# A change to a kernel

A Trainium2 kernel in raw Bass for eight cores. Each change is traced through the code before it is run; then its result is given, and at the end why.

## The inputs

The reference program's inputs, by name, type and shape, before any split over the cores:

~~~text
x: float32 [8, 64, 256, 4]
x_txt: int32 [8, 77]
L0_tok_Wq_w: float32 [64, 64]
L0_tok_Wq_b: float32 [64]
L0_tok_Wk_w: float32 [64, 64]
L0_tok_Wk_b: float32 [64]
L0_tok_Wv_w: float32 [64, 64]
L0_tok_Wv_b: float32 [64]
L0_tok_w_bias: float32 [256, 256]
L0_tok_out_w: float32 [256, 256]
L0_tok_out_b: float32 [256]
L0_tok_ln_g: float32 [256]
L0_tok_ln_b: float32 [256]
L0_tok_local_mask: bool [256, 256]
L0_txt_emb_table: float32 [50257, 64]
L0_txt_conv_w: float32 [3, 64, 64]
L0_txt_conv_b: float32 [64]
L0_txt_spos0: float32 [64, 64]
L0_txt_spos1: float32 [64, 64]
L0_attn_q_proj_weight: float32 [256, 256]
L0_attn_k_proj_weight: float32 [256, 256]
L0_attn_v_proj_weight: float32 [256, 256]
L0_attn_o_proj_weight: float32 [256, 256]
L0_ffn_w_gate: int32 [768, 256]
L0_ffn_w_up: int32 [768, 256]
L0_ffn_w_down: int32 [256, 768]
~~~

## The kernel

This version passes the check below. Parts that the changes do not touch are left out, as marked.

~~~python
from contextlib import ExitStack
import numpy as np
import concourse.bass as bass
from concourse import mybir
CORES = 8
F, L, H4 = 64, 256, 4
MODEL = H4 * F
T = 77
S = L + T
HEADS, HD = 16, 16
HIDDEN = 768
P = 128
CH = MODEL // P
HC = HIDDEN // P
TILES = [(0, P), (P, P), (2 * P, T)]
QT = S // 3
QTE = QT + QT % 2
QW = [S, S - P, T]
QOFF = [0, S, 2 * S - P]
PW = sum(QW)
SB = -(-S // 32)
EPS = 1e-5
MASKED = -1e30
HSCALE = 0.5
WARM, WARM_NORM, WARM_FFN = (3, 3, 2), (6, 2), 7
HPAIRS = HEADS // 2
STK = 64
GROUPS = HEADS // 4
BIG = 256.0
BY_TENSOR = (0, 1, 3, 5)
FIRST = {1: [("W", 0, 0), ("W", 0, 1), ("W", 1, 0), ("W", 1, 1)], 6: [("F", 2, 0)], 7: [("V", 1, 0)]}
BETWEEN = {1: [("Q", 3, 0)], 2: [("Q", 5, 0)],
           3: [("W", 2, 0)], 5: [("V", 0, 1), ("V", 0, 2)], 7: [("V", 1, 1), ("V", 1, 2)]}
AFTER = {1: [("K", 3, 0)], 2: [("K", 5, 0)], 3: [("W", 2, 1)], 4: [("V", 0, 0)]}
def _step(i):
    units = [("T", i - 2, 0)] if i >= 2 else []
    units += [("M", i, 1)] + FIRST.get(i, []) + [("X", i - 1, 0)]
    if i >= 2:
        units += [("T", i - 2, 1)]
    units += BETWEEN.get(i, [])
    if i + 1 < HPAIRS:
        units += [("M", i + 1, 0)]
    return units + AFTER.get(i, [])
UNITS = [("P", 1, 0), ("Q", 0, 0), ("K", 0, 0), ("Q", 1, 0), ("K", 1, 0), ("M", 0, 0), ("M", 0, 1), ("M", 1, 0),
# ... lines 45 to 49 left out
def place(unit):
    kind, pr, f = unit
    if kind == "P":
        return (0, 3)[pr]
    if kind == "M":
        return 1 if f else (0, 2)[pr % 2]
    return (2, 0)[(pr + f + (pr == HPAIRS - 1)) % 2]
def read_out(unit):
    kind, pr, f = unit
    return {"P": ("low_ready", 2 * pr + 2), "M": ("row_max", 2 * pr + f + 1),
            "T": ("exp_done", 3 * pr + 2 * f + 1)}[kind]
FFN_ORDER = (2, 0, 1)
def build(nc, x_mix, x_flat, tokens, pos, wkvq, wbt, maskt, outw, rows3,
# ... lines 63 to 65 left out
    ALU, ACT, AX = mybir.AluOpType, mybir.ActivationFunctionType, mybir.AxisListType
    ctx = ExitStack()
    with ctx:
        def sb(name, shape, dt=f32):
            return ctx.enter_context(nc.sbuf_tensor(name, shape, dt))
        ident = sb("ident", [P, P])
# ... lines 72 to 77 left out
        resid = sb("resid", [P, 3, MODEL])
        tok_sb = sb("tok_sb", [T, 1], i32)
        pos_sb = sb("pos_sb", [T, F])
        emb_sb = sb("emb_sb", [T, F])
        conv_sb = sb("conv_sb", [F + 1, 3, F])
        spos_sb = sb("spos_sb", [P, F])
        xcT = sb("xcT", [F + 1, T + 2])
        selx = sb("selx", [T, 2, F])
        smx = sb("smx", [T, 2])
        ssum = sb("ssum", [T, 2])
        srec = sb("srec", [T, 2])
        selT = sb("selT", [P, T])
        xs = sb("xs", [F + 1, 2, H4, P])
        xf = sb("xf", [P, 2, MODEL])
        xfb = sb("xfb", [P, 2, MODEL])
        wkvq_sb = sb("wkvq_sb", [F + 1, 3 * F])
        wb_sb = sb("wb_sb", [P, 2, L])
        mask_sb = sb("mask_sb", [P, 2, L], u8)
        wbm = sb("wbm", [P, 2, L])
        ew = sb("ew", [P, 2, L])
        outw_sb = sb("outw_sb", [P, CH, MODEL])
        rows_sb = sb("rows_sb", [P, 3, MODEL])
        ekv = sb("ekv", [P, 2, 2, MODEL])
        tq = sb("tq", [P, CH, L])
# ... lines 102 to 104 left out
        yT = sb("yT", [P, CH, L])
# ... lines 106 to 116 left out
        QS = sb("QS", [P, HPAIRS, S + S % 2], f16)
        KS = sb("KS", [P, HPAIRS, S + S % 2], f16)
        V = sb("V", [P, 3, HEADS, 2 * HD])
# ... lines 120 to 125 left out
        scale = sb("scale", [P, SB * 32])
# ... lines 127 to 136 left out
        wgu_sb = sb("wgu_sb", [P, 2, CH, HIDDEN], f16)
        wd_sb = sb("wd_sb", [P, HC, MODEL], f16)
        ones = nc.const_aps.tensor(1.0, [P, 512], bf16)
        PAIRS = [ctx.enter_context(nc.psum_tensor(f"banks{i}", [P, 1024], f32)) for i in range(4)]
        bank = [PAIRS[i // 2][:, 512 * (i % 2):512 * (i % 2) + 512] for i in range(8)]
        VALUES = (bank[0][:, 0:MODEL], bank[1][:, 0:MODEL], bank[7][:, 0:MODEL])
        RES = (bank[2][:, 0:MODEL], bank[5][:, 0:MODEL], bank[6][:, 0:MODEL])
        def stack_bank(u):
            return {0: bank[2:4], 1: bank[4:6]}.get(u[1], (bank[7], bank[7]))["QK".index(u[0])]
        WV = (bank[7], bank[7], bank[3], bank[4])
        MAXIMA = bank[6][:, 0:3 * QTE // 2].bitcast(f16)
        XFT = (bank[7], bank[4], bank[3])
        DEN = ((bank[3], bank[7]), (bank[4], bank[6]))
        LAST = (slice(0, P), slice(P, S))
        LAST_HEADS = (slice(2 * P, S), slice(0, 2 * P))
        GATE_UP = (bank[0:2], bank[4:6])
        DOWN = (bank[2], bank[3], bank[6])
        XT = bank[3:6]
        names = """loaded_tok loaded_x loaded_x_rest loaded_wkvq loaded_wb loaded_mask xfb_ready loaded_text loaded_xf loaded_rows
        loaded_outw loaded_qkv loaded_sel loaded_shift loaded_wo loaded_ffw consts_ready zeros_ready gathered
        dve_consts mix_consts ew_ready
        kv_mm q_mm ek_ready ekv_ready tq_ready sg_ready den_mm num_mm den_inverse gate_by_den y_ready mixout_mm
        mix_bn mix_aggr mix_eps mix_gain mix_rstd resid_ready text_step text_shifted text_tr text_mm text_act
        att_bn att_aggr att_eps att_rstd att_applied
# ... lines 161 to 167 left out
        s = {n: ctx.enter_context(nc.semaphore(n)) for n in names}
        block = ctx.enter_context(nc.Block())
        @block.sync
        def _(sp):
            def load(dst, src, name):
                sp.dma_start(dst, src).then_inc(s[name], 16)
            load(xs[0:F, 0, :, :], x_mix[:, 0, :, :], "loaded_x")
            load(xs[0:F, 1, :, :], x_mix[:, 1, :, :], "loaded_x_rest")
            load(wb_sb[:, :, :], wbt, "loaded_wb")
            load(xf[:, :, :], x_flat, "loaded_xf")
            load(rows_sb[:, :, :], rows3, "loaded_rows")
            load(pos_sb[:, :], pos, "loaded_text")
            load(conv_sb[:, :, :], convw, "loaded_text")
            load(shift_sb[:, :], shift_rows, "loaded_shift")
            load(outw_sb[:, :, :], outw, "loaded_outw")
            load(spos_sb[:, :], spos, "loaded_text")
            load(wqkv_sb[:, :, :, :], wqkv_t, "loaded_qkv")
            load(sel_sb[:, :, :, :], select, "loaded_sel")
            load(wo_sb[:, :, :], wo_t, "loaded_wo")
            sp.wait_ge(s["stack_consts"], 1)
            for pr in range(HPAIRS):
                if pr in BY_TENSOR:
                    continue
                c, row = pr // 4, 2 * HD * (pr % 4)
                for halved, parts in (("high_ready", ((QS, q_hi, (0, 1)), (KS, k_hi, (0, 2)))),
                                      ("low_ready", ((QS, q_lo, (2,)), (KS, k_lo, (1,))))):
                    for qk, (stack, src, slots) in enumerate(parts):
                        sp.wait_ge(s[halved], 2 * c + qk + 1)
                        for slot in slots:
                            sp.dma_start(stack[slot:P:4, pr, 0:S], src[row:row + 2 * HD, c, :]) \
                                .then_inc(s[f"stacks_{pr}"], 16)
            sp.wait_ge(s["final_ready"], 2)
            sp.dma_start(out[0:2 * P, :].rearrange("(t p) m -> p t m", t=2), ost[:, 0:2, :]) \
                .then_inc(s["out_stored"], 16)
            sp.wait_ge(s["final_ready"], 3)
            sp.dma_start(out[2 * P:S, :], ost[0:T, 2, :]).then_inc(s["out_stored"], 16)
            sp.wait_ge(s["out_stored"], 32)
        @block.gpsimd
        def _(pool):
# ... lines 207 to 212 left out
            for m in (ident, identb, ident_h):
                g.affine_select(out=m[:, :], in_=m[:, :], compare_op=ALU.not_equal, fill=1.0, base=0,
                                pattern=[[-1, P]], channel_multiplier=1).then_inc(s["consts_ready"], 1)
            g.affine_select(out=causal[:, :], in_=causal[:, :], compare_op=ALU.is_ge, fill=MASKED, base=0,
                            pattern=[[-1, QT]], channel_multiplier=1).then_inc(s["consts_ready"], 1)
            pool.wait_ge(s["loaded_tok"], 16)
            g.indirect_dma_start(emb_sb[:, :], None, emb, bass.IndirectOffsetOnAxis(tok_sb[:, 0:1], 0)) \
                .then_inc(s["gathered"], 16)
            g.memset(nhalf[:, :], -0.5)
            g.memset(half[:, :], 0.5).then_inc(s["consts_ready"], 1)
            g.memset(V[:, :, :, :], 0.0).then_inc(s["zeros_ready"], 1)
            pool.wait_ge(s["zeros_ready"], 1)
            for b in range(2):
                g.memset(V.rearrange("p t (c b j) w -> p t c b j w", b=2, j=4)[:, :, :, b, :, HD * (1 - b)], 1.0) \
                    .then_inc(s["zeros_ready"], 1)
            def biased_input(t):
                pool.wait_ge(s["loaded_xf"], 16)
                pool.wait_ge(s["loaded_rows"], 16)
                g.tensor_tensor(xfb[:, t, :], xf[:, t, :], rows_sb[:, 0, :], ALU.add).then_inc(s["xfb_ready"], 1)
            def gate(t, c):
                pool.wait_ge(s["den_inverse"], CH * t + c + 1)
                r = slice(P * t, P * t + P)
                g.tensor_tensor(gd[:, c, r], rden[:, c, r], sg[:, c, r], ALU.mult).then_inc(s["gate_by_den"], 1)
            def inverse_root(name, t, count, ve, rs):
                rows = TILES[t][1]
                pool.wait_ge(s[name + "_eps"], count)
                g.tensor_tensor(rs[0:rows, t:t + 1], ve[0:rows, t:t + 1], nhalf[0:rows, 0:1], ALU.pow) \
                    .then_inc(s[name + "_rstd"], 1)
# ... lines 241 to 245 left out
            gate(1, 1)
            biased_input(1)
            inverse_root("mix", 0, 1, ve_m, rs_m)
            pool.wait_ge(s["text_step"], 2)
            g.tensor_tensor(selx[:, :, :], resid[0:T, 2, :].rearrange("p (k w f) -> p k w f", k=2, w=2)[:, :, 0, :],
                            smx[:, :].unsqueeze(2).to_broadcast([T, 2, F]), ALU.subtract).then_inc(s["text_shifted"], 1)
            inverse_root("mix", 1, 2, ve_m, rs_m)
            for t in range(3):
                inverse_root("att", t, t + 1, ve_a, rs_a)
            pool.dma_start(wgu_sb[:, :, :, :], wgu).then_inc(s["loaded_ffw"], 16)
            pool.dma_start(wd_sb[:, :, :], wd).then_inc(s["loaded_ffw"], 16)
            def split_max(pr):
                pool.wait_ge(s["row_max"], 2 * pr + 2)
                if pr >= 2:
                    pool.wait_ge(s["mt_tr"], pr - 1)
                m = mx[0:QT, pr, :, :]
                hi, lo = (mhl[0:QT, pr % 2, :, :].rearrange("p t (e w) -> p t e w", e=2)[:, :, :, 3 + 4 * n]
                          for n in range(2))
                g.tensor_scalar(hi, m, -1.0 / BIG, None, ALU.mult).then_inc(s["maxima_ready"], 1)
                pool.wait_ge(s["maxima_ready"], 3 * pr + 1)
                g.tensor_scalar(mbig[0:QT, :, :], hi, BIG, None, ALU.mult).then_inc(s["maxima_ready"], 1)
                pool.wait_ge(s["maxima_ready"], 3 * pr + 2)
                g.tensor_tensor(lo, m, mbig[0:QT, :, :], ALU.add).then_inc(s["maxima_ready"], 1)
# ... lines 269 to 282 left out
            for c in range(HC - 1):
                pool.wait_ge(s["h_hi"], c + 1)
                g.tensor_tensor(hTl[:, c, :], hh[:, c % 2, :], hTh[:, c, :], ALU.subtract).then_inc(s["h_lo"], 1)
        @block.scalar
        def _(act):
            a = nc.scalar
            act.dma_start(wkvq_sb[:, :], wkvq).then_inc(s["loaded_wkvq"], 16)
            act.dma_start(mask_sb[:, :, :], maskt).then_inc(s["loaded_mask"], 16)
            act.dma_start(tok_sb[:, :], tokens).then_inc(s["loaded_tok"], 16)
            a.activation(wake[0:1, :], ones[0:1, 0:1], ACT.Exp).then_inc(s["ew_ready"], 1)
            for t in range(2):
                act.wait_ge(s["kv_mm"], t + 1)
                a.activation(ekv[:, t, 1, :].rearrange("p (h d) -> p h d", h=H4),
                             bank[t].rearrange("p (h w d) -> p h w d", h=H4, w=2)[:, :, 0, :], ACT.Exp) \
                    .then_inc(s["ek_ready"], 1)
            act.wait_ge(s["mix_consts"], 1)
            a.activation(ew[:, :, :], wbm[:, :, :], ACT.Exp).then_inc(s["ew_ready"], 1)
            act.wait_ge(s["q_mm"], 1)
            a.activation(tq[:, :, :], bank[2].rearrange("p (c l) -> p c l", c=CH), ACT.Tanh, scale=0.5) \
                .then_inc(s["tq_ready"], 1)
            act.wait_ge(s["consts_ready"], 9)
            act.wait_ge(s["tq_ready"], 1)
            a.activation(sg[:, :, :], tq[:, :, :], ACT.Identity, bias=half[:, 0:1], scale=0.5) \
                .then_inc(s["sg_ready"], 1)
            act.wait_ge(s["loaded_shift"], 16)
            act.wait_ge(s["dve_consts"], 4)
            a.activation(KS[:, 1:HPAIRS, :], QS[:, 1:HPAIRS, :], ACT.Identity, bias=shift_sb[:, 0:1]) \
                .then_inc(s["stack_consts"], 1)
            act.wait_ge(s["text_tr"], 1)
            act.wait_ge(s["dve_consts"], 2)
            a.copy(xcT[0:F, 2:T + 2], bank[3][0:F, 0:T]).then_inc(s["text_act"], 1)
            text = resid[0:T, 2, :].rearrange("p (k w f) -> p k w f", k=2, w=2)
            act.wait_ge(s["text_mm"], 1)
            a.copy(text[:, 1, 0, :], bank[7][0:T, 0:F]).then_inc(s["text_act"], 1)
            act.wait_ge(s["text_shifted"], 1)
            a.activation(selx[:, :, :], selx[:, :, :], ACT.Exp).then_inc(s["text_act"], 1)
            act.wait_ge(s["text_tr"], 2)
            a.copy(selT[:, :], bank[6][:, P:P + T]).then_inc(s["text_act"], 1)
            act.wait_ge(s["text_step"], 4)
            act.wait_ge(s["text_mm"], 2)
            for k, src in enumerate((bank[7][0:T, F:2 * F], bank[6][0:T, L:L + F])):
                a.activation(text[:, k, 1, :], src, ACT.Copy, scale=srec[:, k:k + 1]).then_inc(s["text_act"], 1)
            for n in range(2):
                t0, rows = TILES[n]
# ... lines 327 to 329 left out
            def high_halves(pr):
                for qk, dst in enumerate((q_hi, k_hi)):
                    act.wait_ge(s["qk_mm"], 2 * pr + qk + 1)
                    a.copy(dst[:, pr, :], PAIRS[(0, 3)[pr]][:, 512 * qk:512 * qk + S]).then_inc(s["high_ready"], 1)
            def query_stack(pr, src):
                act.wait_ge(s["stack_mm"], 2 * BY_TENSOR.index(pr) + 1)
                a.copy(QS[:, pr, 0:S], src[:, 0:S]).then_inc(s["stacked"], 1)
            def key_stack(pr, src):
                act.wait_ge(s["stack_mm"], 2 * BY_TENSOR.index(pr) + 2)
                a.activation(KS[:, pr, 0:S], src[:, 0:S], ACT.Identity, bias=shift_sb[:, 0:1]).then_inc(s["stacked"], 1)
            def value_copies(t):
                act.wait_ge(s["v_mm"], t + 1)
                rows = TILES[t][1]
                for b in range(2):
                    last = a.copy(V[0:rows, t, :, :].rearrange("p (c b j) w -> p c b j w", b=2, j=4)
                                  [:, :, b, :, HD * b:HD * b + HD],
                                  VALUES[t][0:rows, :].rearrange("p (c b j d) -> p c b j d", b=2, j=4, d=HD)[:, :, b])
                last.then_inc(s["v_ready"], 1)
# ... lines 348 to 375 left out
            for c in range(HC + 1):
# ... lines 377 to 382 left out
                if 0 < c < HC:
                    act.wait_ge(s["h_ready"], c)
                    a.copy(hTh[:, c - 1, :], hh[:, (c - 1) % 2, :]).then_inc(s["h_hi"], 1)
            for n, r in enumerate(LAST):
                act.wait_ge(s["h_last"], n + 1)
                a.copy(hTh[:, HC - 1, r], hh[:, (HC - 1) % 2, r]).then_inc(s["h_hi_last"], 1)
        @block.vector
        def _(dve):
            v = nc.vector
            v.memset(xs[F:F + 1, :, :, :], 1.0).then_inc(s["dve_consts"], 1)
            v.memset(xcT[0:F, 0:2], 0.0)
            v.memset(xcT[F:F + 1, :], 1.0).then_inc(s["dve_consts"], 1)
            v.memset(mhl[:, :, :, :], 0.0).then_inc(s["dve_consts"], 1)
            v.memset(QS[:, 1:HPAIRS, :], 0.0).then_inc(s["dve_consts"], 1)
            v.memset(denr[:, :, :, :], 0.0).then_inc(s["dve_consts"], 1)
            dve.wait_ge(s["loaded_wb"], 16)
            dve.wait_ge(s["loaded_mask"], 16)
            v.tensor_tensor(wbm[:, :, :], wb_sb[:, :, :], mask_sb[:, :, :], ALU.mult).then_inc(s["mix_consts"], 1)
            for t in range(2):
                dve.wait_ge(s["ek_ready"], t + 1)
                v.tensor_tensor(ekv[:, t, 0, :].rearrange("p (h d) -> p h d", h=H4),
                                ekv[:, t, 1, :].rearrange("p (h d) -> p h d", h=H4),
                                bank[t].rearrange("p (h w d) -> p h w d", h=H4, w=2)[:, :, 1, :],
                                ALU.mult).then_inc(s["ekv_ready"], 1)
            xe_x1 = resid[0:T, 2, :].rearrange("p (k w f) -> p k w f", k=2, w=2)
            def average(t):
                r = slice(P * t, P * t + P)
                dve.wait_ge(s["num_mm"], t + 1)
                dve.wait_ge(s["gate_by_den"], CH * t + CH)
                v.tensor_tensor(yT[:, :, r], gd[:, :, r],
                                bank[(5, 0)[t]][:, 0:MODEL].rearrange("p (c l) -> p c l", c=CH), ALU.mult).then_inc(s["y_ready"], 1)
            def invert(t, c):
                dve.wait_ge(s["den_mm"], CH * t + c + 1)
                v.reciprocal(rden[:, c, P * t:P * t + P], DEN[t][c][:, 0:P]) \
                    .then_inc(s["den_inverse"], 1)
            invert(0, 0)
            invert(0, 1)
            invert(1, 0)
            dve.wait_ge(s["loaded_text"], 48)
            dve.wait_ge(s["gathered"], 16)
            v.scalar_tensor_tensor(out=xe_x1[:, 0, 0, :], in0=emb_sb[:, :], scalar=float(F) ** 0.5, in1=pos_sb[:, :],
                                   op0=ALU.mult, op1=ALU.add).then_inc(s["text_step"], 1)
            average(0)
            invert(1, 1)
            class Norm:
                def __init__(self, name, st, mv, ve, rs):
                    self.name, self.st, self.mv, self.ve, self.rs = name, st, mv, ve, rs
                def sums(self, t, src):
                    rows = TILES[t][1]
                    v.bn_stats(self.st[0:rows, t, :], src).then_inc(s[self.name + "_bn"], 1)
                def moments(self, t, count):
                    rows = TILES[t][1]
                    dve.wait_ge(s[self.name + "_bn"], count)
                    v.bn_aggr(self.mv[0:rows, t, :], self.st[0:rows, t, :]).then_inc(s[self.name + "_aggr"], 1)
                def add_eps(self, t, tiles):
                    rows = TILES[t][1]
                    dve.wait_ge(s[self.name + "_aggr"], tiles)
                    v.tensor_scalar(self.ve[0:rows, t:t + 1], self.mv[0:rows, t, 1:2], EPS, None, ALU.add) \
                        .then_inc(s[self.name + "_eps"], 1)
                def apply(self, t, count, src, dst):
                    rows = TILES[t][1]
                    dve.wait_ge(s[self.name + "_rstd"], count)
                    v.tensor_scalar(dst[0:rows, t, :], src, self.mv[0:rows, t, 0:1], self.rs[0:rows, t:t + 1],
                                    ALU.subtract, ALU.mult).then_inc(s[self.name + "_applied"], 1)
            mix = Norm("mix", st_m, mv_m, ve_m, rs_m)
            att = Norm("att", st_a, mv_a, ve_a, rs_a)
            ffn = Norm("ffn", st_f, mv_f, ve_f, rs_f)
            def mixed(t):
                return bank[1 + t][:, 0:MODEL]
            def gain(t):
                dve.wait_ge(s["mix_aggr"], t + 1)
                v.scalar_tensor_tensor(out=hg[:, t, :], in0=mixed(t), scalar=mv_m[:, t, 0:1], in1=rows_sb[:, 1, :],
                                       op0=ALU.subtract, op1=ALU.mult).then_inc(s["mix_gain"], 1)
            def shift(t):
                dve.wait_ge(s["mix_rstd"], t + 1)
                dve.wait_ge(s["mix_gain"], t + 1)
                v.scalar_tensor_tensor(out=resid[:, t, :], in0=hg[:, t, :], scalar=rs_m[:, t:t + 1],
                                       in1=rows_sb[:, 2, :], op0=ALU.mult, op1=ALU.add).then_inc(s["resid_ready"], 1)
# ... lines 461 to 499 left out
            def low_halves(c):
                pair = PAIRS[(0, 3)[c]]
                for qk, (hi, lo) in enumerate(((q_hi, q_lo), (k_hi, k_lo))):
                    dve.wait_ge(s["high_ready"], 2 * c + qk + 1)
                    v.tensor_tensor(lo[:, c, :], pair[:, 512 * qk:512 * qk + S], hi[:, c, :], ALU.subtract) \
                        .then_inc(s["low_ready"], 1)
            def row_max(u, pair):
                _, pr, f = u
                dve.wait_ge(s["row_max_mm"], 2 * pr + f + 1)
                both = pair[0:QT, :].rearrange("p (e w) -> p e w", e=2)
                for t, off in (((0, 0), (1, QT)), ((2, 0),))[f]:
                    last = v.tensor_reduce(mx[0:QT, pr, t, :], both[:, :, off:off + QT * (t + 1)], axis=AX.X,
                                           op=ALU.max)
                last.then_inc(s["row_max"], 1)
            def shift_queries(pr):
                dve.wait_ge(s["mt_tr"], pr + 1)
                q3 = QS[:, pr, 0:S].rearrange("p (t w) -> p t w", t=3)
                v.tensor_tensor(q3, q3, MAXIMA.rearrange("p (t w) -> p t w", t=3)[:, :, 0:QT], ALU.add) \
                    .then_inc(s["shifted"], 1)
            def gather_sums(g):
                dve.wait_ge(s["pv_mm"], g + 1)
                v.transpose(denT[:, :], WV[g][:, 0:32 * SB]).then_inc(s["norm_steps"], 1)
            def invert_sums(g):
                dve.wait_ge(s["norm_steps"], 3 * g + 1)
                v.reciprocal(denr[:, g % 2, :, g % 2],
                             denT[:, :].rearrange("p (b c) -> p b c", c=32)[:, :, HD * (1 - g % 2)]) \
                    .then_inc(s["norm_steps"], 1)
            def spread_inverses(g):
                dve.wait_ge(s["norm_steps"], 3 * g + 2)
                v.transpose(scale[:, :], denr[:, g % 2, :, :].unsqueeze(3).to_broadcast([P, SB, 2, HD])) \
                    .then_inc(s["norm_steps"], 1)
            def normalise(g):
                dve.wait_ge(s["norm_steps"], 3 * g + 3)
                for r in (slice(0, S),) if g < GROUPS - 1 else LAST_HEADS:
                    v.tensor_tensor(oh[:, g, r], scale[:, r], WV[g][:, r], ALU.mult).then_inc(s["normed"], 1)
            def join(g, r, count):
                dve.wait_ge(s["normed"], count)
                v.tensor_tensor(oh[:, g, r], oh[:, g, r], oh[:, g + 1, r], ALU.add).then_inc(s["joined"], 1)
# ... lines 538 to 571 left out
            def attended(t):
                return RES[t][0:TILES[t][1], :]
            def ffn_sums(t, parts):
                dve.wait_ge(s["oproj_mm"], parts)
                ffn.sums(t, attended(t))
            def low_half(n):
                t0, rows = TILES[FFN_ORDER[n]]
                dve.wait_ge(s["fx_hi"], n + 1)
                v.tensor_tensor(xfl[:, :, t0:t0 + rows],
                                XFT[n][:, 0:CH * P].rearrange("p (c w) -> p c w", c=CH)[:, :, 0:rows],
                                xfh[:, :, t0:t0 + rows], ALU.subtract).then_inc(s["fx_lo"], 1)
# ... lines 583 to 614 left out
            for t, (_, rows) in enumerate(TILES):
                dve.wait_ge(s["down_mm"], t + 1)
                v.scalar_tensor_tensor(out=ost[0:rows, t, :], in0=DOWN[t][0:rows, 0:MODEL],
                                       scalar=1.0 / (127.0 * HSCALE), in1=resid[0:rows, t, :],
                                       op0=ALU.mult, op1=ALU.add).then_inc(s["final_ready"], 1)
        @block.tensor
        def _(pe):
            mm, tr = nc.tensor.matmul, nc.tensor.transpose
            def keep_warm(dst, n):
                for _ in range(n):
                    mm(dst, ones[:, 0:P], ones, start=True, stop=True)
            for b, n in zip((7, 3, 4), WARM):
                keep_warm(bank[b], n)
            pe.wait_ge(s["dve_consts"], 1)
            pe.wait_ge(s["loaded_wkvq"], 16)
            for t, name in enumerate(("loaded_x", "loaded_x_rest")):
                pe.wait_ge(s[name], 16)
                for h in range(H4):
                    last = mm(bank[t][:, P * h:P * h + P], xs[:, t, h, :], wkvq_sb[:, 0:2 * F],
                              start=True, stop=True)
                last.then_inc(s["kv_mm"], 1)
            for h in range(H4):
                last = mm(bank[2][F * (h % 2):F * (h % 2) + F, L * (h // 2):L * (h // 2) + L].rearrange("p (t l) -> p t l", t=2),
                          wkvq_sb[:, 2 * F:3 * F], xs[:, :, h, :], start=True, stop=True)
            last.then_inc(s["q_mm"], 1)
            def average(dst, nd, t, c):
                for kt in range(2):
                    last = mm(dst, ekv[:, kt, nd, P * c:P * c + P], ew[:, kt, P * t:P * t + P],
                              start=(kt == 0), stop=(kt == 1))
                return last
            def denominators(t):
                for c in range(CH):
                    average(DEN[t][c][:, 0:P], 1, t, c).then_inc(s["den_mm"], 1)
            def numerators(t):
                for c in range(CH):
                    last = average(bank[(5, 0)[t]][:, P * c:P * c + P], 0, t, c)
                last.then_inc(s["num_mm"], 1)
            pe.wait_ge(s["ew_ready"], 2)
            pe.wait_ge(s["ek_ready"], 2)
            denominators(0)
            pe.wait_ge(s["ekv_ready"], 2)
            numerators(0)
            denominators(1)
            numerators(1)
            pe.wait_ge(s["consts_ready"], 8)
            pe.wait_ge(s["text_step"], 1)
            tr(bank[3][0:F, 0:T], resid[0:T, 2, 0:F], ident[0:T, 0:T]).then_inc(s["text_tr"], 1)
            def mixer_out(t):
                pe.wait_ge(s["y_ready"], t + 1)
                for c in range(CH):
                    mm(bank[1 + t][:, 0:MODEL], yT[:, c, P * t:P * t + P], outw_sb[:, c, :], start=(c == 0), stop=False)
                pe.wait_ge(s["xfb_ready"], t + 1)
                mm(bank[1 + t][:, 0:MODEL], ident[:, :], xfb[:, t, :], start=False, stop=True) \
                    .then_inc(s["mixout_mm"], 1)
            pe.wait_ge(s["loaded_outw"], 16)
            mixer_out(0)
            pe.wait_ge(s["text_act"], 1)
            for tap in range(3):
                last = mm(bank[7][0:T, 0:F], xcT[:, tap:tap + T], conv_sb[:, tap, :], start=(tap == 0), stop=(tap == 2))
            last.then_inc(s["text_mm"], 1)
            pe.wait_ge(s["tq_ready"], 1)
            mixer_out(1)
            pe.wait_ge(s["text_act"], 3)
            tr(bank[6][:, P:P + T], selx[:, :, :].rearrange("p k f -> p (k f)"), ident[0:T, 0:T]) \
                .then_inc(s["text_tr"], 1)
            pe.wait_ge(s["text_act"], 4)
            for k, dst in enumerate((bank[7][0:T, F:2 * F], bank[6][0:T, L:L + F])):
                last = mm(dst, selT[F * k:F * k + F, :], spos_sb[F * k:F * k + F, :], start=True, stop=True)
            last.then_inc(s["text_mm"], 1)
            keep_warm(bank[4], WARM_NORM[0])
            def project(dst, qk, c, t0, cols):
                for kc in range(CH):
                    last = mm(dst[:, t0:t0 + cols], wqkv_sb[:, qk, kc, P * c:P * c + P], xlnT[:, kc, t0:t0 + cols],
                              start=(kc == 0), stop=(kc == CH - 1))
                return last
            def values(t, kc):
                t0, rows = TILES[t]
                dst = VALUES[t]
                last = mm(dst[0:rows, :], xlnT[:, kc, t0:t0 + rows], wqkv_sb[:, 2, kc, :], start=(kc == 0),
                          stop=(kc == CH - 1), skip_group_check=True)
                if kc == CH - 1:
                    last.then_inc(s["v_mm"], 1)
            pe.wait_ge(s["loaded_qkv"], 16)
            def columns(n):
                pe.wait_ge(s["att_applied"], n + 1)
                rows = TILES[n][1]
                for c in range(CH):
                    last = tr(XT[n][:, P * c:P * c + rows], xln[0:rows, n, P * c:P * c + P], ident[0:rows, 0:rows])
                last.then_inc(s["xt_tr"], 1)
            def first_projections(n, qk):
                if n < 2:
                    pe.wait_ge(s["xt_copied"], n + 1)
                else:
                    pe.wait_ge(s["xt_copied_last"], 1)
                last = project(PAIRS[0][:, 512 * qk:512 * qk + S], qk, 0, *TILES[n])
                if n == 2:
                    last.then_inc(s["qk_mm"], 1)
            columns(0)
            keep_warm(bank[5], WARM_NORM[1])
            first_projections(0, 0)
            columns(1)
            first_projections(0, 1)
# ... lines 717 to 720 left out
            def projections(c, t):
                for qk in range(2):
                    last = project(PAIRS[3][:, 512 * qk:512 * qk + S], qk, c, *TILES[t])
                    if t == 2:
                        last.then_inc(s["qk_mm"], 1)
            def stack(pr, qk, dst):
                hi, lo = ((q_hi, q_lo), (k_hi, k_lo))[qk]
                c = pr // 4
                pe.wait_ge(s["high_ready"], 2 * c + qk + 1)
                mm(dst[:, 0:S], sel_sb[:, pr % 4, 2 * qk, :], hi[:, c, :], start=True, stop=False)
                pe.wait_ge(s["low_ready"], 2 * c + qk + 1)
                mm(dst[:, 0:S], sel_sb[:, pr % 4, 2 * qk + 1, :], lo[:, c, :], start=False, stop=True) \
                    .then_inc(s["stack_mm"], 1)
# ... lines 734 to 787 left out
            def residual_tokens(f):
                for t in ((0, 1), (2,))[f]:
                    rows = TILES[t][1]
                    mm(RES[t][0:rows, :], ident[0:rows, 0:rows], resid[0:rows, t, :], start=True, stop=False,
                       skip_group_check=True)
            def out_projection(g, f):
                pe.wait_ge(s["joined"], 3 - f if g else 1)
                for t in ((0, 1), (2,))[f]:
                    t0, rows = TILES[t]
                    last = mm(RES[t][0:rows, :], oh[:, g, t0:t0 + rows], wo_sb[:, g // 2, :], start=False,
                              stop=(g == 2), skip_group_check=True)
                    if g == 2:
                        last.then_inc(s["oproj_mm"], 1)
# ... lines 801 to 853 left out
            def ffn_columns(n):
                t = FFN_ORDER[n]
                rows = TILES[t][1]
                pe.wait_ge(s["ffn_applied"], n + 1)
                for c in range(CH):
                    last = tr(XFT[n][:, P * c:P * c + rows], xlnf[0:rows, t, P * c:P * c + P], ident[0:rows, 0:rows])
                last.then_inc(s["fxt_tr"], 1)
            def first_chunk(n, x, halved):
                t0, rows = TILES[FFN_ORDER[n]]
                pe.wait_ge(s[halved], n + 1)
                for gu, done in enumerate(("gate_mm", "up_mm")):
                    for kc in range(CH):
                        last = mm(GATE_UP[0][gu][:, t0:t0 + rows], wgu_sb[:, gu, kc, 0:P], x[:, kc, t0:t0 + rows],
                                  start=(kc == 0 and x is xfh), stop=(kc == CH - 1 and x is xfl), skip_group_check=True)
                    if n == 2 and x is xfl:
                        last.then_inc(s[done], 1)
# ... lines 870 to 879 left out
            def ffn_product(dst, gu, c, name):
                for kc in range(CH):
                    for x in (xfh, xfl):
                        last = mm(dst[:, 0:S], wgu_sb[:, gu, kc, P * c:P * c + P], x[:, kc, :],
                                  start=(kc == 0 and x is xfh), stop=(kc == CH - 1 and x is xfl))
                last.then_inc(s[name], 1)
# ... lines 886 to 897 left out
                    def down(x, t):
                        t0, rows = TILES[t]
                        return mm(DOWN[t][0:rows, 0:MODEL], x[:, k, t0:t0 + rows], wd_sb[:, k, :],
                                  start=(k == 0 and x is hTh), stop=(k == HC - 1 and x is hTl), skip_group_check=True)
# ... lines 902 to 913 left out
def kernel(**inputs):
# ... lines 915 to 918 left out
    def halves(w):
        return w.T.reshape(-1, P, w.shape[0]).transpose(1, 0, 2)
# ... lines 921 to 932 left out
    pos = np.concatenate([np.sin(angle), np.cos(angle)], -1).astype(np.float32)
    conv = np.concatenate([x["L0_txt_conv_w"].transpose(1, 0, 2), np.zeros((1, 3, F), np.float32)], 0)
    conv[F, 2, :] = x["L0_txt_conv_b"]
    wo = x["L0_attn_o_proj_weight"].T.reshape(2, 2, 4, HD, MODEL).transpose(2, 1, 3, 0, 4)
    wkvq = np.concatenate([np.concatenate([x[f"L0_tok_W{n}_w"].T, x[f"L0_tok_W{n}_b"][None]], 0) for n in "kvq"], 1)
    shared = dict(
        pos=pos, wkvq=wkvq,
        wbt=halves(x["L0_tok_w_bias"]), maskt=halves(x["L0_tok_local_mask"]),
        outw=x["L0_tok_out_w"].reshape(CH, P, MODEL).transpose(1, 0, 2),
# ... lines 942 to 944 left out
        spos=np.concatenate([x["L0_txt_spos0"], x["L0_txt_spos1"]], 0),
# ... lines 946 to 948 left out
        wgu=np.stack([halves(x["L0_ffn_w_gate"]), halves(x["L0_ffn_w_up"])], 1),
        wd=halves(x["L0_ffn_w_down"]),
    )
    xm = x["x"]
    own = dict(
        x_mix=xm.reshape(CORES, F, 2, P, H4).transpose(0, 1, 2, 4, 3),
        x_flat=xm.transpose(0, 2, 3, 1).reshape(CORES, 2, P, MODEL).transpose(0, 2, 1, 3),
        tokens=x["x_txt"].reshape(CORES, T, 1),
    )
# ... lines 958 to 963 left out
    for name, a in sent[0].items():
        dt = mb.dt.uint8 if a.dtype == bool else mb.dt.from_np(a.dtype)
        args[name[3:]] = nc.dram_tensor(name, a.shape, dt, kind="ExternalInput").ap()
    args["out"] = nc.dram_tensor("out", (S, MODEL), mb.dt.float32, kind="ExternalOutput").ap()
# ... lines 968 to 971 left out
~~~

## The check

Each version is built for the chip and then run in the instruction-level simulator with its race detector on. The run must end, and the outputs must be finite and agree with the reference within bounds. A version can fail by a data race, a semaphore race, a deadlock, NaN or inf, wrong values, a read of memory that it has not written, or a refusal by the build. The simulator fills memory that was never written with NaN and refuses most reads of bytes that still belong to an earlier tile.

## Change 1, to the kernel above

~~~diff
--- before.py
+++ after.py
@@ -87,10 +87,14 @@
         ssum = sb("ssum", [T, 2])
         srec = sb("srec", [T, 2])
         selT = sb("selT", [P, T])
-        xs = sb("xs", [F + 1, 2, H4, P])
+        xs = sb("xs", [P, 2, 2, P])
         xf = sb("xf", [P, 2, MODEL])
         xfb = sb("xfb", [P, 2, MODEL])
-        wkvq_sb = sb("wkvq_sb", [F + 1, 3 * F])
+        wkvq_sb = sb("wkvq_sb", [P, 5 * F + 1])
+        pick = sb("pick", [P, P], bf16)
+        bias_parts = sb("bias_parts", [P, 2 * F], bf16)
+        bias_rest = sb("bias_rest", [P, 2 * F])
+        half_bq = sb("half_bq", [P, 1])
         wb_sb = sb("wb_sb", [P, 2, L])
         mask_sb = sb("mask_sb", [P, 2, L], u8)
         wbm = sb("wbm", [P, 2, L])
@@ -146,15 +150,20 @@
         WV = (bank[7], bank[7], bank[3], bank[4])
         MAXIMA = bank[6][:, 0:3 * QTE // 2].bitcast(f16)
         XFT = (bank[7], bank[4], bank[3])
-        DEN = ((bank[3], bank[7]), (bank[4], bank[6]))
+        DEN = ((bank[5], bank[6]), (bank[0], bank[1]))
+        ROWS = (slice(0, F), slice(F, P))
+        def by_head(a):
+            return a.rearrange("p (q r d) -> p r q d", q=2, r=2)
+        def keys_values(t, kv):
+            return PAIRS[t].rearrange("p (r z q w d) -> p r z q w d", r=2, z=2, q=2, w=2)[:, :, 0, :, kv, :]
         LAST = (slice(0, P), slice(P, S))
         LAST_HEADS = (slice(2 * P, S), slice(0, 2 * P))
         GATE_UP = (bank[0:2], bank[4:6])
         DOWN = (bank[2], bank[3], bank[6])
         XT = bank[3:6]
         names = """loaded_tok loaded_x loaded_x_rest loaded_wkvq loaded_wb loaded_mask xfb_ready loaded_text loaded_xf loaded_rows
-        loaded_outw loaded_qkv loaded_sel loaded_shift loaded_wo loaded_ffw consts_ready zeros_ready gathered
-        dve_consts mix_consts ew_ready
+        loaded_outw loaded_qkv loaded_sel loaded_shift loaded_wo loaded_ffw consts_ready zeros_ready stack_zeros gathered
+        dve_consts picked bias_split half_bias mix_consts ew_ready
         kv_mm q_mm ek_ready ekv_ready tq_ready sg_ready den_mm num_mm den_inverse gate_by_den y_ready mixout_mm
         mix_bn mix_aggr mix_eps mix_gain mix_rstd resid_ready text_step text_shifted text_tr text_mm text_act
         att_bn att_aggr att_eps att_rstd att_applied
@@ -171,16 +180,17 @@
         def _(sp):
             def load(dst, src, name):
                 sp.dma_start(dst, src).then_inc(s[name], 16)
-            load(xs[0:F, 0, :, :], x_mix[:, 0, :, :], "loaded_x")
-            load(xs[0:F, 1, :, :], x_mix[:, 1, :, :], "loaded_x_rest")
+            load(xs[:, 0, :, :], x_mix[:, 0, :, :], "loaded_x")
+            load(xs[:, 1, :, :], x_mix[:, 1, :, :], "loaded_x_rest")
             load(wb_sb[:, :, :], wbt, "loaded_wb")
+            load(pos_sb[:, :], pos, "loaded_text")
+            load(conv_sb[:, :, :], convw, "loaded_text")
+            load(outw_sb[:, :, :], outw, "loaded_outw")
             load(xf[:, :, :], x_flat, "loaded_xf")
             load(rows_sb[:, :, :], rows3, "loaded_rows")
-            load(pos_sb[:, :], pos, "loaded_text")
-            load(conv_sb[:, :, :], convw, "loaded_text")
+            load(spos_sb[:, :], spos, "loaded_text")
             load(shift_sb[:, :], shift_rows, "loaded_shift")
-            load(outw_sb[:, :, :], outw, "loaded_outw")
-            load(spos_sb[:, :], spos, "loaded_text")
+            sp.wait_ge(s["gathered"], 16)
             load(wqkv_sb[:, :, :, :], wqkv_t, "loaded_qkv")
             load(sel_sb[:, :, :, :], select, "loaded_sel")
             load(wo_sb[:, :, :], wo_t, "loaded_wo")
@@ -220,6 +230,7 @@
                 .then_inc(s["gathered"], 16)
             g.memset(nhalf[:, :], -0.5)
             g.memset(half[:, :], 0.5).then_inc(s["consts_ready"], 1)
+            g.memset(QS[:, 1:HPAIRS, :], 0.0).then_inc(s["stack_zeros"], 1)
             g.memset(V[:, :, :, :], 0.0).then_inc(s["zeros_ready"], 1)
             pool.wait_ge(s["zeros_ready"], 1)
             for b in range(2):
@@ -246,14 +257,14 @@
             gate(1, 1)
             biased_input(1)
             inverse_root("mix", 0, 1, ve_m, rs_m)
+            pool.dma_start(wgu_sb[:, :, :, :], wgu).then_inc(s["loaded_ffw"], 16)
             pool.wait_ge(s["text_step"], 2)
             g.tensor_tensor(selx[:, :, :], resid[0:T, 2, :].rearrange("p (k w f) -> p k w f", k=2, w=2)[:, :, 0, :],
                             smx[:, :].unsqueeze(2).to_broadcast([T, 2, F]), ALU.subtract).then_inc(s["text_shifted"], 1)
             inverse_root("mix", 1, 2, ve_m, rs_m)
+            pool.dma_start(wd_sb[:, :, :], wd).then_inc(s["loaded_ffw"], 16)
             for t in range(3):
                 inverse_root("att", t, t + 1, ve_a, rs_a)
-            pool.dma_start(wgu_sb[:, :, :, :], wgu).then_inc(s["loaded_ffw"], 16)
-            pool.dma_start(wd_sb[:, :, :], wd).then_inc(s["loaded_ffw"], 16)
             def split_max(pr):
                 pool.wait_ge(s["row_max"], 2 * pr + 2)
                 if pr >= 2:
@@ -286,41 +297,42 @@
         @block.scalar
         def _(act):
             a = nc.scalar
+            act.dma_start(tok_sb[:, :], tokens).then_inc(s["loaded_tok"], 16)
             act.dma_start(wkvq_sb[:, :], wkvq).then_inc(s["loaded_wkvq"], 16)
             act.dma_start(mask_sb[:, :, :], maskt).then_inc(s["loaded_mask"], 16)
-            act.dma_start(tok_sb[:, :], tokens).then_inc(s["loaded_tok"], 16)
             a.activation(wake[0:1, :], ones[0:1, 0:1], ACT.Exp).then_inc(s["ew_ready"], 1)
             for t in range(2):
                 act.wait_ge(s["kv_mm"], t + 1)
-                a.activation(ekv[:, t, 1, :].rearrange("p (h d) -> p h d", h=H4),
-                             bank[t].rearrange("p (h w d) -> p h w d", h=H4, w=2)[:, :, 0, :], ACT.Exp) \
+                a.activation(by_head(ekv[:, t, 1, :]), keys_values(t, 0), ACT.Exp) \
                     .then_inc(s["ek_ready"], 1)
             act.wait_ge(s["mix_consts"], 1)
             a.activation(ew[:, :, :], wbm[:, :, :], ACT.Exp).then_inc(s["ew_ready"], 1)
             act.wait_ge(s["q_mm"], 1)
-            a.activation(tq[:, :, :], bank[2].rearrange("p (c l) -> p c l", c=CH), ACT.Tanh, scale=0.5) \
+            act.wait_ge(s["half_bias"], 1)
+            a.activation(tq[:, :, :], bank[4].rearrange("p (c l) -> p c l", c=CH), ACT.Tanh,
+                         bias=half_bq[:, 0:1], scale=0.5) \
                 .then_inc(s["tq_ready"], 1)
             act.wait_ge(s["consts_ready"], 9)
             act.wait_ge(s["tq_ready"], 1)
             a.activation(sg[:, :, :], tq[:, :, :], ACT.Identity, bias=half[:, 0:1], scale=0.5) \
                 .then_inc(s["sg_ready"], 1)
             act.wait_ge(s["loaded_shift"], 16)
-            act.wait_ge(s["dve_consts"], 4)
+            act.wait_ge(s["stack_zeros"], 1)
             a.activation(KS[:, 1:HPAIRS, :], QS[:, 1:HPAIRS, :], ACT.Identity, bias=shift_sb[:, 0:1]) \
                 .then_inc(s["stack_consts"], 1)
             act.wait_ge(s["text_tr"], 1)
             act.wait_ge(s["dve_consts"], 2)
-            a.copy(xcT[0:F, 2:T + 2], bank[3][0:F, 0:T]).then_inc(s["text_act"], 1)
+            a.copy(xcT[0:F, 2:T + 2], bank[5][0:F, 0:T]).then_inc(s["text_act"], 1)
             text = resid[0:T, 2, :].rearrange("p (k w f) -> p k w f", k=2, w=2)
             act.wait_ge(s["text_mm"], 1)
-            a.copy(text[:, 1, 0, :], bank[7][0:T, 0:F]).then_inc(s["text_act"], 1)
+            a.copy(text[:, 1, 0, :], bank[6][0:T, 0:F]).then_inc(s["text_act"], 1)
             act.wait_ge(s["text_shifted"], 1)
             a.activation(selx[:, :, :], selx[:, :, :], ACT.Exp).then_inc(s["text_act"], 1)
             act.wait_ge(s["text_tr"], 2)
-            a.copy(selT[:, :], bank[6][:, P:P + T]).then_inc(s["text_act"], 1)
+            a.copy(selT[:, :], bank[5][:, P:P + T]).then_inc(s["text_act"], 1)
             act.wait_ge(s["text_step"], 4)
             act.wait_ge(s["text_mm"], 2)
-            for k, src in enumerate((bank[7][0:T, F:2 * F], bank[6][0:T, L:L + F])):
+            for k, src in enumerate((bank[6][0:T, F:2 * F], bank[5][0:T, L:L + F])):
                 a.activation(text[:, k, 1, :], src, ACT.Copy, scale=srec[:, k:k + 1]).then_inc(s["text_act"], 1)
             for n in range(2):
                 t0, rows = TILES[n]
@@ -389,40 +401,50 @@
         @block.vector
         def _(dve):
             v = nc.vector
-            v.memset(xs[F:F + 1, :, :, :], 1.0).then_inc(s["dve_consts"], 1)
+            v.memset(pick[:, :], 0.0).then_inc(s["dve_consts"], 1)
+            dve.wait_ge(s["dve_consts"], 1)
+            for row in (0, F, F + 32):
+                v.memset(pick[row:row + 1, :], 1.0).then_inc(s["picked"], 1)
             v.memset(xcT[0:F, 0:2], 0.0)
             v.memset(xcT[F:F + 1, :], 1.0).then_inc(s["dve_consts"], 1)
             v.memset(mhl[:, :, :, :], 0.0).then_inc(s["dve_consts"], 1)
-            v.memset(QS[:, 1:HPAIRS, :], 0.0).then_inc(s["dve_consts"], 1)
+            dve.wait_ge(s["loaded_wkvq"], 16)
+            bias = wkvq_sb[:, 3 * F:5 * F]
+            v.tensor_copy(bias_parts[:, :], bias).then_inc(s["bias_split"], 1)
+            v.tensor_scalar(half_bq[:, :], wkvq_sb[:, 5 * F:5 * F + 1], 0.5, None, ALU.mult).then_inc(s["half_bias"], 1)
+            dve.wait_ge(s["bias_split"], 1)
+            v.tensor_tensor(bias_rest[:, :], bias, bias_parts[:, :], ALU.subtract).then_inc(s["bias_split"], 1)
+            dve.wait_ge(s["bias_split"], 2)
+            v.tensor_copy(bias_parts[F:P, :], bias_rest[F:P, :]).then_inc(s["bias_split"], 1)
+            dve.wait_ge(s["bias_split"], 3)
+            v.tensor_tensor(bias_parts[F + 32:P, :], bias_rest[F + 32:P, :], bias_parts[F + 32:P, :], ALU.subtract) \
+                .then_inc(s["bias_split"], 1)
             v.memset(denr[:, :, :, :], 0.0).then_inc(s["dve_consts"], 1)
             dve.wait_ge(s["loaded_wb"], 16)
             dve.wait_ge(s["loaded_mask"], 16)
             v.tensor_tensor(wbm[:, :, :], wb_sb[:, :, :], mask_sb[:, :, :], ALU.mult).then_inc(s["mix_consts"], 1)
             for t in range(2):
                 dve.wait_ge(s["ek_ready"], t + 1)
-                v.tensor_tensor(ekv[:, t, 0, :].rearrange("p (h d) -> p h d", h=H4),
-                                ekv[:, t, 1, :].rearrange("p (h d) -> p h d", h=H4),
-                                bank[t].rearrange("p (h w d) -> p h w d", h=H4, w=2)[:, :, 1, :],
-                                ALU.mult).then_inc(s["ekv_ready"], 1)
+                v.tensor_tensor(by_head(ekv[:, t, 0, :]), by_head(ekv[:, t, 1, :]), keys_values(t, 1), ALU.mult).then_inc(s["ekv_ready"], 1)
             xe_x1 = resid[0:T, 2, :].rearrange("p (k w f) -> p k w f", k=2, w=2)
             def average(t):
                 r = slice(P * t, P * t + P)
                 dve.wait_ge(s["num_mm"], t + 1)
                 dve.wait_ge(s["gate_by_den"], CH * t + CH)
                 v.tensor_tensor(yT[:, :, r], gd[:, :, r],
-                                bank[(5, 0)[t]][:, 0:MODEL].rearrange("p (c l) -> p c l", c=CH), ALU.mult).then_inc(s["y_ready"], 1)
+                                bank[(7, 2)[t]][:, 0:MODEL].rearrange("p (c l) -> p c l", c=CH), ALU.mult).then_inc(s["y_ready"], 1)
             def invert(t, c):
                 dve.wait_ge(s["den_mm"], CH * t + c + 1)
                 v.reciprocal(rden[:, c, P * t:P * t + P], DEN[t][c][:, 0:P]) \
                     .then_inc(s["den_inverse"], 1)
             invert(0, 0)
             invert(0, 1)
-            invert(1, 0)
+            average(0)
             dve.wait_ge(s["loaded_text"], 48)
             dve.wait_ge(s["gathered"], 16)
             v.scalar_tensor_tensor(out=xe_x1[:, 0, 0, :], in0=emb_sb[:, :], scalar=float(F) ** 0.5, in1=pos_sb[:, :],
                                    op0=ALU.mult, op1=ALU.add).then_inc(s["text_step"], 1)
-            average(0)
+            invert(1, 0)
             invert(1, 1)
             class Norm:
                 def __init__(self, name, st, mv, ve, rs):
@@ -448,7 +470,7 @@
             att = Norm("att", st_a, mv_a, ve_a, rs_a)
             ffn = Norm("ffn", st_f, mv_f, ve_f, rs_f)
             def mixed(t):
-                return bank[1 + t][:, 0:MODEL]
+                return bank[3 + t][:, 0:MODEL]
             def gain(t):
                 dve.wait_ge(s["mix_aggr"], t + 1)
                 v.scalar_tensor_tensor(out=hg[:, t, :], in0=mixed(t), scalar=mv_m[:, t, 0:1], in1=rows_sb[:, 1, :],
@@ -623,19 +645,26 @@
             def keep_warm(dst, n):
                 for _ in range(n):
                     mm(dst, ones[:, 0:P], ones, start=True, stop=True)
-            for b, n in zip((7, 3, 4), WARM):
+            for b, n in zip((7, 6, 3), WARM):
                 keep_warm(bank[b], n)
-            pe.wait_ge(s["dve_consts"], 1)
+            pe.wait_ge(s["picked"], 3)
             pe.wait_ge(s["loaded_wkvq"], 16)
             for t, name in enumerate(("loaded_x", "loaded_x_rest")):
                 pe.wait_ge(s[name], 16)
-                for h in range(H4):
-                    last = mm(bank[t][:, P * h:P * h + P], xs[:, t, h, :], wkvq_sb[:, 0:2 * F],
-                              start=True, stop=True)
+                for hp in range(2):
+                    for r, half_bank in zip(ROWS, bank[2 * t:2 * t + 2]):
+                        mm(half_bank[:, P * hp:P * hp + P], xs[r, t, hp, :], wkvq_sb[r, 0:2 * F],
+                           start=(hp == 0), stop=False, skip_group_check=True)
+                pe.wait_ge(s["bias_split"], 4)
+                for half_bank in bank[2 * t:2 * t + 2]:
+                    last = mm(half_bank[:, 0:2 * P], pick[:, :],
+                              bias_parts[:, :].unsqueeze(1).to_broadcast([P, 2, P]),
+                              start=False, stop=True, skip_group_check=True)
                 last.then_inc(s["kv_mm"], 1)
-            for h in range(H4):
-                last = mm(bank[2][F * (h % 2):F * (h % 2) + F, L * (h // 2):L * (h // 2) + L].rearrange("p (t l) -> p t l", t=2),
-                          wkvq_sb[:, 2 * F:3 * F], xs[:, :, h, :], start=True, stop=True)
+            for hp in range(2):
+                for r in ROWS:
+                    last = mm(bank[4][r, L * hp:L * hp + L].rearrange("p (t l) -> p t l", t=2),
+                              wkvq_sb[r, 2 * F:3 * F], xs[r, :, hp, :], start=True, stop=True)
             last.then_inc(s["q_mm"], 1)
             def average(dst, nd, t, c):
                 for kt in range(2):
@@ -647,7 +676,7 @@
                     average(DEN[t][c][:, 0:P], 1, t, c).then_inc(s["den_mm"], 1)
             def numerators(t):
                 for c in range(CH):
-                    last = average(bank[(5, 0)[t]][:, P * c:P * c + P], 0, t, c)
+                    last = average(bank[(7, 2)[t]][:, P * c:P * c + P], 0, t, c)
                 last.then_inc(s["num_mm"], 1)
             pe.wait_ge(s["ew_ready"], 2)
             pe.wait_ge(s["ek_ready"], 2)
@@ -658,30 +687,30 @@
             numerators(1)
             pe.wait_ge(s["consts_ready"], 8)
             pe.wait_ge(s["text_step"], 1)
-            tr(bank[3][0:F, 0:T], resid[0:T, 2, 0:F], ident[0:T, 0:T]).then_inc(s["text_tr"], 1)
+            tr(bank[5][0:F, 0:T], resid[0:T, 2, 0:F], ident[0:T, 0:T]).then_inc(s["text_tr"], 1)
             def mixer_out(t):
                 pe.wait_ge(s["y_ready"], t + 1)
                 for c in range(CH):
-                    mm(bank[1 + t][:, 0:MODEL], yT[:, c, P * t:P * t + P], outw_sb[:, c, :], start=(c == 0), stop=False)
+                    mm(bank[3 + t][:, 0:MODEL], yT[:, c, P * t:P * t + P], outw_sb[:, c, :], start=(c == 0), stop=False)
                 pe.wait_ge(s["xfb_ready"], t + 1)
-                mm(bank[1 + t][:, 0:MODEL], ident[:, :], xfb[:, t, :], start=False, stop=True) \
+                mm(bank[3 + t][:, 0:MODEL], ident[:, :], xfb[:, t, :], start=False, stop=True) \
                     .then_inc(s["mixout_mm"], 1)
             pe.wait_ge(s["loaded_outw"], 16)
             mixer_out(0)
             pe.wait_ge(s["text_act"], 1)
             for tap in range(3):
-                last = mm(bank[7][0:T, 0:F], xcT[:, tap:tap + T], conv_sb[:, tap, :], start=(tap == 0), stop=(tap == 2))
+                last = mm(bank[6][0:T, 0:F], xcT[:, tap:tap + T], conv_sb[:, tap, :], start=(tap == 0), stop=(tap == 2))
             last.then_inc(s["text_mm"], 1)
             pe.wait_ge(s["tq_ready"], 1)
             mixer_out(1)
             pe.wait_ge(s["text_act"], 3)
-            tr(bank[6][:, P:P + T], selx[:, :, :].rearrange("p k f -> p (k f)"), ident[0:T, 0:T]) \
+            tr(bank[5][:, P:P + T], selx[:, :, :].rearrange("p k f -> p (k f)"), ident[0:T, 0:T]) \
                 .then_inc(s["text_tr"], 1)
             pe.wait_ge(s["text_act"], 4)
-            for k, dst in enumerate((bank[7][0:T, F:2 * F], bank[6][0:T, L:L + F])):
+            for k, dst in enumerate((bank[6][0:T, F:2 * F], bank[5][0:T, L:L + F])):
                 last = mm(dst, selT[F * k:F * k + F, :], spos_sb[F * k:F * k + F, :], start=True, stop=True)
             last.then_inc(s["text_mm"], 1)
-            keep_warm(bank[4], WARM_NORM[0])
+            keep_warm(bank[7], WARM_NORM[0])
             def project(dst, qk, c, t0, cols):
                 for kc in range(CH):
                     last = mm(dst[:, t0:t0 + cols], wqkv_sb[:, qk, kc, P * c:P * c + P], xlnT[:, kc, t0:t0 + cols],
@@ -710,7 +739,7 @@
                 if n == 2:
                     last.then_inc(s["qk_mm"], 1)
             columns(0)
-            keep_warm(bank[5], WARM_NORM[1])
+            keep_warm(bank[7], WARM_NORM[1])
             first_projections(0, 0)
             columns(1)
             first_projections(0, 1)
@@ -934,7 +963,9 @@
     conv = np.concatenate([x["L0_txt_conv_w"].transpose(1, 0, 2), np.zeros((1, 3, F), np.float32)], 0)
     conv[F, 2, :] = x["L0_txt_conv_b"]
     wo = x["L0_attn_o_proj_weight"].T.reshape(2, 2, 4, HD, MODEL).transpose(2, 1, 3, 0, 4)
-    wkvq = np.concatenate([np.concatenate([x[f"L0_tok_W{n}_w"].T, x[f"L0_tok_W{n}_b"][None]], 0) for n in "kvq"], 1)
+    kv_bias = np.concatenate([x["L0_tok_Wk_b"], x["L0_tok_Wv_b"]])
+    wkvq = np.concatenate([np.tile(np.concatenate([x[f"L0_tok_W{n}_w"].T for n in "kvq"], 1), (2, 1)),
+                           np.broadcast_to(kv_bias[None], (P, 2 * F)), np.tile(x["L0_tok_Wq_b"], 2)[:, None]], 1)
     shared = dict(
         pos=pos, wkvq=wkvq,
         wbt=halves(x["L0_tok_w_bias"]), maskt=halves(x["L0_tok_local_mask"]),
@@ -951,7 +982,7 @@
     )
     xm = x["x"]
     own = dict(
-        x_mix=xm.reshape(CORES, F, 2, P, H4).transpose(0, 1, 2, 4, 3),
+        x_mix=xm.reshape(CORES, F, 2, P, 2, 2).transpose(0, 5, 1, 2, 4, 3).reshape(CORES, P, 2, 2, P),
         x_flat=xm.transpose(0, 2, 3, 1).reshape(CORES, 2, P, MODEL).transpose(0, 2, 1, 3),
         tokens=x["x_txt"].reshape(CORES, T, 1),
     )
~~~

### Trace

1. Hunks in order.
- `xs` becomes `[P,2,2,P]`; `wkvq_sb` becomes `[P,5F+1]`; `pick`, `bias_parts` (bf16), `bias_rest` and `half_bq` are new.
- `DEN` moves to banks (5,6),(0,1); `ROWS`, `by_head` and `keys_values` are new; semaphores `stack_zeros`, `picked`, `bias_split`, `half_bias` are added.
- sync: loads reordered, full-partition `xs` loads, a wait on `gathered`.
- gpsimd: zeroes `QS`; the two FFN loads move earlier.
- scalar: token load first, new views, q in bank 4 with a bias, text banks 5 and 6.
- vector: `pick`, bias split, `dve_consts` one shorter, `average(0)` earlier, numerators in 7 and 2, `mixed` in 3 and 4.
- tensor: row-tiled K/V/Q, a bias product, new banks.
- host: `wkvq` and `x_mix` layouts.

2. Host layout. `x_mix` splits head h into (q,r), h = 2q + r, and `transpose(0, 5, 1, 2, 4, 3)` gives (r,F), t, q, P: partition 64r+f, shape [128,2,2,128], equal to `xs`. `wkvq` is 192 tiled weight columns, 128 bias columns and 1 q-bias column: 321 = 5·64+1. Both fill all 128 rows, so no row is unwritten.

3. K/V values. For t=0, hp=0, r=0: `xs[0:64,0,0,:]` times `wkvq_sb[0:64,0:128]` goes to bank 0 columns 0:128; r=1 goes to bank 1. For hp=1, columns 128:256 follow with `start=False`. Does that add to stale data? The hp=0 `start` cleared the bits of the whole bank in all four quadrants, and only columns 0:128 were set again, so 128:256 overwrite, by the bit rule in the Trainium skill's PSUM page. The bias product with `start=False` then adds over 0:256. For t=1 the same happens in banks 2 and 3. `keep_warm` on banks 7, 6 and 3 comes earlier on the same engine.

4. Bias sum. `pick` has ones in rows 0, 64 and 96, so each output row gets `bias_parts[0]+[64]+[96]`. Row 0 is bf16(bias). Rows 64:128 are overwritten with bf16(rest), and rows 96:128 then become rest minus that. The sum is a three-part split of the fp32 bias. Waits: `bias_split` 1 guards the first subtract, 2 guards the overwrite of `bias_parts[F:P]` after its read, 3 guards the last subtract, and the tensor engine waits for 4. `pick` rows wait on `dve_consts` 1 and the tensor engine on `picked` 3. The last subtract starts both inputs at partition 96: one quadrant. All starts are 0, 64 or 96.

5. Is the bias product a legal operand? Stationary and moving are both bf16, K=128, M=128, N=2·128=256, one bank. The moving view is [128,2,128] with a zero step and the output is written flat as [128,256]; element counts agree. The q product instead reshapes its output to match. Whether the builder wants equal ranks is not shown by these lines, so no refusal follows from them.

6. Views. `PAIRS[t]` splits as 2·2·2·2·64 = 1024: r steps 512 (the bank), z=0, q steps 128, w picks key or value. `by_head` views 256 as q·128+r·64+d permuted to r,q,d. Both are [128,2,2,64]: three free dims, which the three 3-D patterns of the vector tensor-tensor form hold. Only one input is PSUM. Head 2q+r lands in its own channels, as before.

7. Q. hp is the column half and r the partition half of bank 4: channel 128·hp+64r+d, the former layout. `half_bq` is 0.5·bq, and `scale=0.5` gives 0.5(q+bq). ACT waits on `half_bias` 1. Do r=0 and r=1 collide, being different row tiles in one bank? They write partitions 0:64 and 64:128, thus different column tiles and quadrants. The skill's PSUM page quotes a vendor sentence forbidding different row tiles on one bank at once, yet measured the error for one bank × quadrant, and quadrant separation is what it reports as clean for different engines. This stays the least certain access; the K/V products, which do share quadrants, use separate banks.

8. Banks 0 to 3 reused. `denominators(1)` writes 0 and 1 and `numerators(1)` writes 2, both after `ekv_ready` 2; that vector product follows `ek_ready`, so both readers of banks 0–3 are finished. `mixer_out(0)` writes bank 3 later still. `mixer_out(1)` writes bank 4 after `tq_ready` 1, q's only reader.

9. Banks 5, 6 and 7. `invert(0,0)` and `invert(0,1)` read 5 and 6; `text_step` 1 comes after them on the vector queue, and the tensor engine waits on it before the transpose to bank 5. Convolution into bank 6 comes after that and `text_act` 1. The second transpose into bank 5 columns 128:205 waits `text_act` 3. The position products wait `text_act` 4: bank 6 columns 64:128, bank 5 columns 256:320, two row tiles in two banks. `keep_warm(bank[7])` follows `y_ready` 1, the last read of the bank-7 numerators. ACT may still be reading 5 and 6 then, so moving the second warm-up off bank 5 was needed, and it was moved.

10. Attention entry. `columns(0)` writes bank 3 after `att_applied` 1, which depends on the residual from `gain(0)`; `columns(1)` writes bank 4 likewise; `columns(2)`, bank 5, needs the normalised text tile, hence ACT's last reads of bank 5. `first_projections` writes banks 0 and 1, whose inverses preceded `y_ready` 2, already waited for in `mixer_out(1)`. Bank 6 still ends with a text read as before; its next writer's call is in lines left out, but the change adds no later reader than before there.

11. Deadlock. Vector order is now `invert(0,0)`, `invert(0,1)`, `average(0)`, text, `invert(1,0)`, `invert(1,1)`. `average(0)` needs `num_mm` 1 (after `ekv_ready` 2) and `gate_by_den` 2, from the two first gates needing `den_inverse` 2 and the sigmoid. The sigmoid needs `q_mm`, `half_bias` and `consts_ready` 9, all earlier. `gate(1,0)` needs `den_inverse` 3, after `text_step`; it cannot precede the tile-0 gates if `gate_by_den` counts in their order. The sync wait on `gathered` sits after the text, outw, xf, rows and shift loads; the gather needs only the token load from ACT's queue. No cycle.

12. Counts. `dve_consts` now ends at 4: pick 1, xcT 2, mhl 3, denr 4. The printed ACT wait of 4 became `stack_zeros`, and the wait of 2 still covers xcT. Could a left-out line wait for 5? The printed writers and readers of `denr` are vector instructions and wait on `norm_steps`; the rest is not guessed. `loaded_text` still receives 48 and `loaded_ffw` still 32.

13. `QS`. gpsimd zeroes pairs 1–7 and increments `stack_zeros`; ACT waits before copying to `KS`, and the stack DMAs wait on `stack_consts`. ACT's own `query_stack` writes come after that wait in its queue.

14. Space. `xs` shrinks by 2048 bytes per partition; the additions are 516+256+256+512+4 = 1544. No growth.

15. Weighing. No certain fault was found. The riskiest new access is the pair of q row tiles in bank 4, closed by `bank[4][r, L * hp:L * hp + L]`, which puts them in different quadrants; next is the flat output of the bias product. The forecast is that the version passes.

Verdict before the run: it passes the check (chance of passing: 75 in 100).

### Result

The version passed the check. It also gave the right result on a Trainium2 chip.

## Why change 1 passed

A near version read memory that it had not written, or went out of bounds:

~~~text
RuntimeError: Attempt to read data for psum tensor banks1 (id: 2) accessed memory that's partially uninitialized
~~~

From that version to this one:

~~~diff
--- before.py
+++ after.py
@@ -646,5 +646,5 @@
                 for _ in range(n):
                     mm(dst, ones[:, 0:P], ones, start=True, stop=True)
-            for b, n in zip((7, 6, 5), WARM):
+            for b, n in zip((7, 6, 3), WARM):
                 keep_warm(bank[b], n)
             pe.wait_ge(s["picked"], 3)
~~~

The version holds because every bank in `WV = (bank[7], bank[7], bank[3], bank[4])` gets a full 512-column write early.

`gather_sums` reads `WV[g][:, 0:32 * SB]`. With S = 333 and SB = 11 that is 352 columns. Apart from the warm-up and the q product, the printed writes to these banks span at most S columns, so columns 333 to 351 need some earlier write.

The old warm-up wrote banks 7, 3 and 4, exactly the set in `WV`. The change moves it to `zip((7, 6, 3), WARM)`, which keeps 7 and 3. Bank 4 is covered because the q product now fills all 128 partitions and both 256-column halves of `bank[4]`.

The near version warmed (7, 6, 5), which left bank 3 with narrower printed writes only, among them the key and value products, `mixer_out(0)` and `columns(0)`, which write 0:256, and `stack`, which writes 0:S. The message names `banks1`, the tensor of banks 2 and 3, as partially uninitialized. The differing line swaps bank 5 for bank 3, so the reader is likely `gather_sums(2)`; the message does not name the instruction. `keys_values` does not explain it: its reads stay inside 0:256, which the products write.

The deciding rule, that a read of unwritten PSUM bytes stops the run, comes from the message and the stated check.

The trace in hindsight. One clause is loose: step 12 says that the printed writers of `denr` wait on `norm_steps`, but its memset waits on no `norm_steps` count; nothing in the forecast turned on it. The forecast rested on steps 3 to 13, yet none of them met the real risk. Step 3 mentions the warm-up only for its order before the products. No step compares the 352 columns read by `gather_sums` with the 333 used, or sees that warming bank 3 initialises its tail.

The result settles the doubt of step 5 about the flat output of the bias product, and the open question of step 12 about a hidden `dve_consts` wait. The two q row tiles of step 7 gave the right result on the chip. Steps 10, 11 and 12 leaned in part on left-out lines: the next writer of bank 6, the order of the first gates, and possible further `dve_consts` waits.

To carry over. When warm-up products or other early writes move to different PSUM banks, check each later read that is rounded up past its data, such as `32 * SB` against S, for a full-width write still made to that bank.
